# A change to a kernel

A Trainium2 kernel in raw Bass. Each change is traced through the code before it is run; then its result is given, and at the end why.

## The inputs

From the reference program:

~~~python
kernel_name = 'mk_adaln_attn_ffn_d1_seqx_r8_e2ea29'
~~~

The reference program's inputs, by name, type and shape:

~~~text
x: float32 [8, 128, 128]
fside_BxSxS_0: float32 [8, 128, 128]
itok_B_18_1004: int32 [8]
condB_tauraws: float32 [8]
cond_256: float32 [8, 32]
condB_bn2: float32 [8]
cond_1024: float32 [8, 128]
L0_cond_Wq: float32 [128, 128]
L0_cond_bq: float32 [128]
L0_cond_Wk: float32 [128, 128]
L0_cond_bk: float32 [128]
L0_cond_Wv: float32 [128, 128]
L0_cond_bv: float32 [128]
L0_cond_Wo: float32 [128, 128]
L0_cond_bo: float32 [128]
L0_cond_b_prev: float32 [1, 1, 128]
L0_cond_b_self: float32 [1, 1, 128]
L0_attn_wq: float32 [128, 128]
L0_attn_wkv: float32 [256, 128]
L0_attn_wo: float32 [128, 128]
L0_attn_gamma: float32 [128]
L0_attn_beta: float32 [128]
L0_cond2_tau_ctx: float32 []
L0_cond2_Wg: float32 [128, 256]
L0_cond2_bg: float32 [128]
L0_cond2_Wn1: float32 [32, 128]
L0_cond2_bn1: float32 [32]
L0_cond2_Wsoma: float32 [128, 128]
L0_cond2_bsoma: float32 [128]
L0_cond2_Wtemp: float32 [128, 128]
L0_cond2_btemp: float32 [128]
L0_cond2_Wout: float32 [128, 128]
L0_cond2_gamma: float32 [128]
L0_cond2_beta: float32 [128]
L0_ffn_W1: float32 [8, 128, 512]
L0_ffn_b1: float32 [8, 512]
L0_ffn_W2: float32 [8, 512, 128]
L0_ffn_b2: float32 [8, 128]
L0_ffn_Wr: float32 [128, 8]
L0_ffn_br: float32 [8]
~~~

## The kernel

This version passes the check below. Parts that the changes do not touch are left out, as marked.

~~~python
from contextlib import ExitStack
import concourse.bass as bass
from concourse import mybir
ALU = mybir.AluOpType
ACT = mybir.ActivationFunctionType
AX = mybir.AxisListType
F32 = mybir.dt.float32
BF16 = mybir.dt.bfloat16
I32 = mybir.dt.int32
U32 = mybir.dt.uint32
def fused_layer(nc, A, out):
    NB, T, D = A["x"].shape
    H = 16
    DH = D // H
    G = H // 4
    HALF = NB // 2
    HT = HALF * T
    NT = NB * T
    WINDOW = 16
    NE, _, FF = A["L0_ffn_W1"].shape
    FC = FF // 128
    ND = A["cond_1024"].shape[0]
    NH1 = A["cond_256"].shape[1]
    TILES = NT // 128 + NE - 1
    SCALE = float(DH) ** -0.5
    MASKED = -1.0e30
    EPS = 1e-5
    PRODUCTS = ((0, 1, 2, 0, 1, 0), (0, 0, 0, 1, 1, 2))
    NSLOT = len(PRODUCTS[0])
# ... lines 30 to 36 stand in the diff
        sem = lambda name: ctx.enter_context(nc.semaphore(name))
        dram = lambda name, shape, dt=F32: nc.dram_tensor(name, shape, dt).ap()
        ident = sb("ident", [128, 128])
        identb = sb("identb", [128, 128], BF16)
        bandb = sb("bandb", [128, 128], BF16)
        onesb = sb("onesb", [128, 128], BF16)
        ones_row = sb("ones_row", [1, NT], BF16)
        mask_rows = sb("mask_rows", [NB, T], BF16)
        mask_row = sb("mask_row", [1, NB, T], BF16)
        pos_rows = sb("pos_rows", [NB, T])
        len_i = sb("len_i", [NB, 1], I32)
        len_f = sb("len_f", [NB, 1])
        wqkv = sb("wqkv", [128, 3, D])
        wo = sb("wo", [128, D])
# ... lines 51 to 53 left out
        heads = sb("heads", [128, H])
# ... lines 55 to 59 left out
        s2_tok = rows[:].rearrange("p b c -> p (b c)")[:, 0:NB * D].rearrange("p (b c) -> p b c", b=NB)
        xT = sb("xT", [128, NT])
        s2T = sb("s2T", [128, NT])
        qf = sb("qf", [128, 2, HT])
        parts = sb("parts", [128, 2, 2, 3, HT], BF16)
        rest = sb("rest", [128, 2, HT])
        Qs_all = sb("Qs", [128, 2, H, HT], BF16)
        Ks_all = sb("Ks", [128, 2, H, HT], BF16)
        Qs, Ks = Qs_all[0:KROWS], Ks_all[0:KROWS]
        w_dh = sb("w_dh", [128, 2, D])
        v_self = sb("v_self", [128, NB, D])
        late = sb("late", [128, NE * D // 2 + 2 * FF])
        v_pad = sb("v_pad", [128, NB, H, 32])
        prodT = sb("prodT", [128, HT])
# ... lines 74 to 79 stand in the diff
        pv_sb = sb("pv_sb", [128, 2, 256])
        den = sb("den", [128, 2, H])
        rden = sb("rden", [128, 2, H])
        wv = sb("wv", [128, 2, D])
        attn = sb("attn", [128, 2, D])
        attnT = sb("attnT", [128, NT])
        w_raw = sb("w_raw", [128, 3, D])
        wo_raw = sb("wo_raw", [128, D])
        wB = sb("wB", [128, 3, D])
        woT = sb("woT", [128, D])
        y0T = sb("y0T", [128, NT])
        stats = sb("stats", [128, NB, 6])
        mv = sb("mv", [128, NB, 2])
        rstd = sb("rstd", [128, NB])
# ... lines 94 to 170 left out
        hsT = cut3(v_room, NB * D, 2, FF)
        ys = cut3(v_room, NB * D + 2 * FF, TILES, D)
        b_rows = t_room.bitcast(BF16)[0:KROWS, 0:NE * D].rearrange("p (e f) -> p e f", e=NE)
        W1_tile = cut3(t_room, NE * D // 2, 2, FF)
        b_raw = flat(rows, "p b c -> p (b c)")[0:NE, 0:D]
        b_rest = flat(rows, "p b c -> p (b c)")[0:NE, D:2 * D]
        xb = x_tok
        s2bT, xbT = y0T, attnT
        b_dram = dram("b_dram", (3, NE, D), BF16)
        z_dram = dram("z_dram", (TILES * 128, ROW))
        ps = [ctx.enter_context(nc.psum_tensor(f"ps{i}", [128, 512], F32)) for i in range(8)]
        MAX_BANKS, SCORE_BANKS, VALUE_BANKS = ps[0:2], ps[2:4], ps[4:6]
        ZS_CUTS = (0, 2, 7, TILES)
        zs_part = lambda i: sum(i >= c for c in ZS_CUTS[1:])
# ... lines 185 to 192 stand in the diff
        HANDOFF = [half * HALF * G + HALF * G - 1 + LAG_OUT for half in range(2)]
        WINDOW_AT = UNITS + LAG_VALUES
        LAG_WVALUES, LAG_WOUT = 2, 5
        TURNS = WINDOW_AT + UNITS + LAG_WOUT
        FRONT_AT = WINDOW_AT + HALF * G - 1 + LAG_WOUT + 6
        HIDDEN_AT = WINDOW_AT + UNITS + 1
        def handoff(t, step):
            return [half for half in range(2) if t == HANDOFF[half] + step]
        order = [("trS2_0", 6), ("trX_0", 7), ("qT_0", 0), ("kT_0", 1), ("trS2_1", 4), ("trX_1", 5), ("qT_1", 2),
                 ("kT_1", 3), ("ks_0", 7)]
        alternating = []
        for t in range(TURNS):
            if t in PREPARE:
# ... lines 206 to 211 stand in the diff
                u = t - lag
                if 0 <= u < UNITS and u % G == G - 1:
                    alternating += [f"{name}_{u // G}"]
            alternating += [f"y0T_{half}" for half in handoff(t, Y0)]
            u = t - WINDOW_AT - LAG_WOUT
            if 0 <= u < UNITS and u % G == G - 1:
                alternating += [f"y_{u // G}"]
            alternating += {FRONT_AT: ["x1T_0"], FRONT_AT + 1: ["ctxT_0"], FRONT_AT + 2: ["gate_0"],
                            HIDDEN_AT: ["h1_0"]}.get(t, [])
        alternating += ["mod_0", "x1T_1", "ctxT_1", "h1_1", "mod_1", "gate_1",
                        "tg_0", "o_0", "tg_1", "o_1", "tg_2", "oT_0", "o_2", "oT_1", "lg_0", "lg_1", "rank"]
        order += [(name, 6 + n % 2) for n, name in enumerate(alternating)]
        order += [("soma_0", 4), ("soma_1", 5)]
# ... lines 225 to 231 left out
        bank_of = lambda name: ps[job[name][0]]
        def job_wait_free(eng, name):
            bank, n = job[name]
            if n:
                eng.wait_ge(bank_read[bank], n)
        def job_full(ins, name):
            ins.then_inc(bank_full[job[name][0]], 1)
        def job_wait_full(eng, name):
            eng.wait_ge(bank_full[job[name][0]], job[name][1] + 1)
        def job_read(ins, name):
            ins.then_inc(bank_read[job[name][0]], 1)
        def job_wait_read(eng, name):
            eng.wait_ge(bank_read[job[name][0]], job[name][1] + 1)
        ld_wv = sem("ld_wv")
        ld_s2, ld_x = [sem(f"ld_s2_{i}") for i in range(2)], [sem(f"ld_x_{i}") for i in range(2)]
        ld_wa, ld_cols, ld_len = sem("ld_wa"), sem("ld_cols"), sem("ld_len")
        mask_row_in = sem("mask_row_in")
        consts_ready = sem("consts_ready")
        vpad_zero = sem("vpad_zero")
        row_ready = sem("row_ready")
        split_ready = sem("split_ready")
        ld_bqk, s2b_ready, xb_in_ready, heads_ready = sem("ld_bqk"), sem("s2b_ready"), sem("xb_in_ready"), sem("heads_ready")
        high_ready = sem("high_ready")
        stack_in = [sem(f"stack_in{i}") for i in range(2)]
        rows_in = [sem("rows_in0"), sem("rows_in1")]
        max_scores_full, max_scores_read = sem("max_scores_full"), sem("max_scores_read")
        scores_full, scores_read = sem("scores_full"), sem("scores_read")
# ... lines 259 to 264 stand in the diff
        norm_step = sem("norm_step")
        dve_step = sem("dve_step")
        pool_step = sem("pool_step")
        stack_zero = [sem(f"stack_zero{i}") for i in range(2)]
        wdh_ready = sem("wdh_ready")
        rest_ready = sem("rest_ready")
        mid_ready = sem("mid_ready")
        mask_row_ready = sem("mask_row_ready")
        ld_wb, ld_wcr, ld_c, ld_f, ld_brow = sem("ld_wb"), sem("ld_wcr"), sem("ld_c"), sem("ld_f"), sem("ld_brow")
        ld_tau, ld_braw, ld_g1, ld_blend = sem("ld_tau"), sem("ld_braw"), sem("ld_g1"), sem("ld_blend")
        window_scores_full, window_scores_read = sem("window_scores_full"), sem("window_scores_read")
        vpad_clear = sem("vpad_clear")
        shift_ready, z_scaled = sem("shift_ready"), sem("z_scaled")
        stats_ready = sem("stats_ready")
# ... lines 279 to 300 left out
        half_of = lambda b: b // HALF
        whole = lambda which, n: P[:, n, :] if which == 0 and n < 2 else qf[:, which, :]
        tokens_of = lambda batches: slice(batches[0] * T, (batches[-1] + 1) * T)
        pair_head = lambda g, j: 8 * (g // 2) + 2 * j + g % 2
        quad_head = lambda g, j: 4 * j + g
        bc_mid = lambda ap, n: ap.unsqueeze(1).broadcast_to([ap.shape[0], n, ap.shape[1]])
        bc_last = lambda ap, n: ap.unsqueeze(2).broadcast_to([ap.shape[0], ap.shape[1], n])
        block = ctx.enter_context(nc.Block())
        @block.sync
        def _(sp):
# ... lines 311 to 313 left out
                sp.dma_start(s2_tok[:, bs], A["fside_BxSxS_0"][bs].rearrange("b s c -> s b c")).then_inc(ld_s2[half], 16)
                sp.dma_start(x_tok[:, bs], A["x"][bs].rearrange("b s c -> s b c")).then_inc(ld_x[half], 16)
            tokens_in(0)
            sp.dma_start(cols[:, BPREV:BPREV + 1], A["L0_cond_b_prev"].rearrange("a b c -> c (a b)")).then_inc(ld_cols, 16)
            sp.dma_start(cols[:, BSELF:BSELF + 1], A["L0_cond_b_self"].rearrange("a b c -> c (a b)")).then_inc(ld_cols, 16)
            for i, n in ((BQ, "q"), (BK, "k")):
                sp.dma_start(cols[:, i:i + 1], A[f"L0_cond_b{n}"].rearrange("(h d o) -> d h o", d=DH, o=1),
                             allow_slow_non_contiguous=True).then_inc(ld_bqk, 16)
            tokens_in(1)
            sp.dma_start(wqkv[:, 2, :], A["L0_cond_Wv"]).then_inc(ld_wv, 16)
            sp.dma_start(tau[:, 0:1], A["L0_cond2_tau_ctx"].partition_broadcast(128)).then_inc(ld_tau, 16)
            sp.dma_start(tau[:, 1:], A["condB_tauraws"].partition_broadcast(128)).then_inc(ld_tau, 16)
            def constant_rows(half):
                sp.wait_ge(mask_row_in, 16)
# ... lines 328 to 333 stand in the diff
                    for which, stack in enumerate((Qs, Ks)):
                        sp.wait_ge((high_ready, mid_ready, split_ready)[part], 2 * n + which + 1)
                        for slot in range(NSLOT):
                            if PRODUCTS[which][slot] == part:
                                sp.dma_start(stack[2 * slot:KROWS:SPAN, half], parts[:, half, which, part, :])\
                                    .then_inc(stack_in[half], 16)
                    if n == 0 and part == 0:
                        constant_rows(0)
            sp.wait_ge(stack_zero[0], 2)
            sp.wait_ge(row_ready, 1)
            stack_up(0, 0)
            sp.dma_start(wo[:], A["L0_cond_Wo"]).then_inc(ld_wb, 16)
            sp.dma_start(w_raw[:, 0, :], A["L0_attn_wq"]).then_inc(ld_wb, 16)
            sp.dma_start(w_raw[:, 1:3, :], A["L0_attn_wkv"].rearrange("(a p) c -> p a c", a=2)).then_inc(ld_wb, 16)
# ... lines 348 to 363 left out
            sp.dma_start(wn2_raw[:], A["cond_256"]).then_inc(ld_wcr, 16)
            sp.dma_start(b1_raw[:], A["L0_ffn_b1"].rearrange("e (c p) -> (e c) p", p=128)).then_inc(ld_wcr, 16)
            for dst, n in ((bg_bc, "L0_cond2_bg"), (bn2_bc, "condB_bn2"), (gamma2, "L0_cond2_gamma"),
                           (beta2, "L0_cond2_beta"), (br_bc, "L0_ffn_br")):
                sp.dma_start(dst[:], A[n].partition_broadcast(128)).then_inc(ld_c, 16)
            sp.dma_start(cols[:, BSOMA:BSOMA + 1], col(A["L0_cond2_bsoma"])).then_inc(ld_c, 16)
            sp.dma_start(cols[:, BTEMP:BTEMP + 1], col(A["L0_cond2_btemp"])).then_inc(ld_c, 16)
            sp.dma_start(cols[0:NH1, BN1:BN1 + 1], col(A["L0_cond2_bn1"])).then_inc(ld_c, 16)
            sp.dma_start(wr[:], A["L0_ffn_Wr"]).then_inc(ld_c, 16)
            sp.dma_start(gb2[:, 0:1], col(A["L0_cond2_gamma"])).then_inc(ld_c, 16)
            sp.dma_start(gb2[:, 1:2], col(A["L0_cond2_beta"])).then_inc(ld_c, 16)
            sp.wait_ge(tile_zero, 1)
            sp.dma_start(z_dram.rearrange("(i p) c -> p i c", p=128), bc_mid(empty_row[:], TILES)).then_inc(z_zeroed, 16)
            sp.wait_ge(b_split, 3)
# ... lines 378 to 384 stand in the diff
            sp.dma_start(b_rows[0:3], b_dram).then_inc(ld_brow, 16)
            sp.wait_ge(window_scores_full, G * NB)
            sp.dma_start(W1[:], A["L0_ffn_W1"].rearrange("e d f -> d e f")).then_inc(ld_f, 16)
            sp.dma_start(W2[:], A["L0_ffn_W2"].rearrange("e (k p) d -> p e k d", p=128)).then_inc(ld_f, 16)
            sp.wait_ge(z_out, 16 * NB)
            for k in range(3):
                a, z_ = ZS_CUTS[k], ZS_CUTS[k + 1]
                sp.dma_start(zs[:, a:z_, :], z_dram[a * 128:z_ * 128].rearrange("(i p) c -> p i c", p=128))\
                    .then_inc(zs_in[k], 16)
        @block.gpsimd
        def _(pool):
            steps = [0]
            def link(ins):
                steps[0] += 1
# ... lines 399 to 403 left out
            pool.affine_select(ident[:], ident[:], pattern=[[1, 128]], compare_op=ALU.is_equal, fill=0.0,
                               base=0, channel_multiplier=-1).then_inc(consts_ready, 1)
            link(pool.memset(ones_row[:, HT:2 * HT], 0.0))
            pool.memset(ones_row[:, 0:HT], 1.0).then_inc(row_ready, 1)
            link(pool.iota(pos_rows[:], pattern=[[1, T]], base=0, channel_multiplier=0,
                           allow_small_or_imprecise_dtypes=True))
            pool.wait_ge(consts_ready, 1)
            pool.tensor_copy(identb[:], ident[:]).then_inc(consts_ready, 1)
            zero_rows(Ks, 0)
# ... lines 413 to 418 left out
            def zero_values(half):
                bs = slice(half * HALF, half * HALF + HALF)
                link(pool.memset(v_pad[:, bs], 0.0))
                link(pool.memset(v_pad[:, bs, 0:H:2, DH:DH + 1], 1.0))
                pool.memset(v_pad[:, bs, 1:H:2, 16 + DH:17 + DH], 1.0).then_inc(vpad_zero, 1)
            zero_values(0)
            zero_rows(Ks, 1)
            zero_rows(Qs, 1)
# ... lines 427 to 464 left out
            job_wait_full(pool, "trS2_1")
            pool.iota(rows[:, :, TOKEN:TOKEN + 1].bitcast(I32), pattern=[[T, NB], [0, 1]], base=0, channel_multiplier=1)\
                .then_inc(token_no, 1)
            def clear_values(half):
                pool.wait_ge(pv_done, G * HALF * (half + 1))
                bs = slice(half * HALF, half * HALF + HALF)
                for g, (a, z_) in enumerate(((DH, DH + 1), (16, 17 + DH), (0, DH + 1), (16, 16 + DH))):
                    m = pool.memset(v_pad[:, bs, g:H:G, a:z_], 0.0)
# ... lines 473 to 477 left out
            job_wait_full(pool, "trX_1")
            pool.tensor_tensor(xb[:], x_tok[:], bc_mid(beta1[:], NB), ALU.add).then_inc(xb_ready, 1)
# ... lines 480 to 488 left out
            for b in range(NB):
                k = b % NG
                pool.wait_ge(gated_ready, half_of(b) + 1)
                pool.wait_ge(mod_ready, half_of(b) + 1)
# ... lines 493 to 495 left out
                link(pool.tensor_tensor(Gb[:, k, ds, :], bc_mid(wgate[:, b, :], PD), blend[:, ds, :], ALU.mult))
                pool.tensor_tensor(Gb[:, k, ds, :], Gb[:, k, ds, :], bc_last(mod[:, b, ds], D), ALU.mult)\
                    .then_inc(blend_pool, 1)
            def norm_z(half):
                bs = slice(half * HALF, half * HALF + HALF)
                pool.wait_ge(z_scaled, half + 1)
                link(pool.tensor_tensor(z[:, bs, :], z[:, bs, :], bc_mid(gamma2[:], HALF), ALU.mult))
                pool.tensor_tensor(z[:, bs, :], z[:, bs, :], bc_mid(beta2[:], HALF), ALU.add).then_inc(z_ready, 1)
# ... lines 504 to 528 left out
        def _(pe):
            def transposes(name, src, count, wait=None):
                job_wait_free(pe, name)
                for i in range(count):
                    m = pe.transpose(bank_of(name)[:, i * 128:(i + 1) * 128], src(i), ident[:])
                job_full(m, name)
            def dense(name, lhsT, rhs, cols_, start=True):
                job_wait_free(pe, name)
                m = pe.matmul(bank_of(name)[:, 0:cols_], lhsT, rhs, start=True, stop=True)
                job_full(m, name)
            def transpose_inputs(half):
                if half == 0:
                    pe.wait_ge(consts_ready, 1)
# ... lines 542 to 545 left out
            def project_q(half):
                cs = slice(half * HT, half * HT + HT)
                pe.wait_ge(s2b_ready, half + 1)
                dense(f"qT_{half}", w_dh[:, 0, :], s2bT[:, cs], HT)
            def project_k(half):
                cs = slice(half * HT, half * HT + HT)
                pe.wait_ge(xb_in_ready, half + 1)
                dense(f"kT_{half}", w_dh[:, 1, :], xbT[:, cs], HT)
            def project_self_k(half):
                dense(f"ks_{half}", w_dh[:, 1, :], s2bT[:, half * HT:half * HT + HT], HT)
            def sum_self(half):
# ... lines 557 to 559 left out
                job_wait_free(pe, name)
                for i in range(HALF):
                    m = pe.matmul(bank_of(name)[:, i * H:(i + 1) * H], prodT[:, i * T:(i + 1) * T], heads[:],
                                  start=True, stop=True)
                job_full(m, name)
            def four_batches(name, half, src, rhs):
                job_wait_free(pe, name)
                for i in range(HALF):
                    b = half * HALF + i
                    m = pe.matmul(bank_of(name)[:, i * D:(i + 1) * D], src[:, b * T:(b + 1) * T], rhs, start=True, stop=True)
                job_full(m, name)
            def router_job():
                pe.wait_ge(wrg_ready, 1)
                pe.wait_ge(mean_ready, 1)
                job_wait_free(pe, "wR")
                bank = bank_of("wR")
                pe.matmul(bank[:, 0:NE], mean_mat[:], wr_g[:], start=True, stop=True)
                m = pe.matmul(bank[:, NE:2 * NE], gb2[:, 1:2].broadcast_to([128, 128]), wr[:], start=True, stop=True)
                job_full(m, "wR")
            def stacked(stack, b, h):
                return stack[:, half_of(b), h, (b % HALF) * T:(b % HALF + 1) * T]
            def scores_max(b, g):
                u = b * G + g
                if u == 0:
# ... lines 584 to 590 stand in the diff
                for j in range(4):
                    h = 4 * g + j
# ... lines 593 to 601 stand in the diff
                if u >= 2:
                    pe.wait_ge(scores_read, u - 1)
# ... lines 604 to 611 stand in the diff
                pe.wait_ge(scores_read, u + 1)
                if u == 0:
                    job_wait_read(pe, "trS2_1")
                    job_wait_read(pe, "trX_1")
                if g == 0:
                    job_wait_read(pe, f"vp_{half_of(b)}")
                    if b >= 2:
                        pe.wait_ge(pv_read, b - 1)
                for j in range(4):
                    m = pe.matmul(VALUE_BANKS[b % 2][32 * j:32 * j + 32, g // 2 * T:(g // 2 + 1) * T],
                                  v_pad[:, b, pair_head(g, j), :], P[:, u % 3, j * T:(j + 1) * T],
                                  start=(g % 2 == 0), stop=(g % 2 == 1))
                m.then_inc(pv_done, 1)
            def wide(name, lhsT, rhs):
                dense(name, lhsT, rhs, HT)
            def project_window_y(half):
                job_wait_read(pe, f"attnT_{half * HALF + HALF - 1}")
                wide(f"y0T_{half}", wo[:], attnT[:, half * HT:half * HT + HT])
            def project_window_qk(half):
                job_wait_read(pe, "wB")
                job_wait_read(pe, f"y0T_{half}")
                wide(f"bq_{half}", wB[:, 0, :], y0T[:, half * HT:half * HT + HT])
                wide(f"bk_{half}", wB[:, 1, :], y0T[:, half * HT:half * HT + HT])
            def project_window_v(half):
                four_batches(f"bv_{half}", half, y0T, wB[:, 2, :])
            def spread_blend(part):
                name = f"bl_{part}"
                job_wait_free(pe, name)
                for i in range(ND // 2):
                    d = part * (ND // 2) + i
                    m = pe.matmul(bank_of(name)[:, i * D:(i + 1) * D], bl_col[:, d:d + 1].broadcast_to([128, 128]), ident[:],
                                  start=True, stop=True)
                job_full(m, name)
            def weight_job(i):
                if i == 1:
# ... lines 647 to 649 left out
                    job_wait_free(pe, "blT")
                    job_full(pe.transpose(bank_of("blT")[:, 0:ND], blend_raw[:], ident[0:ND, 0:ND]), "blT")
                if i == 2:
                    job_wait_free(pe, "wO")
                    bank = bank_of("wO")
                    pe.transpose(bank[:, 0:128], wo_raw[:], ident[:])
                    pe.matmul(bank[:, 128:256], cols[:, BV:BV + 1].broadcast_to([128, 128]), wo[:], start=True, stop=False)
                    pe.matmul(bank[:, 128:256], ident[:], bo_bc[:], start=False, stop=True)
                    pe.matmul(bank[:, 256:257], wo[:], cols[:, BV:BV + 1], start=True, stop=False)
                    job_full(pe.matmul(bank[:, 256:257], ident[:], cols[:, BO:BO + 1], start=False, stop=True), "wO")
# ... lines 660 to 666 left out
                if i == 4:
                    job_wait_free(pe, "wC2")
# ... lines 669 to 672 left out
                    job_full(pe.transpose(bank[:, 256:256 + NE * FC], b1_raw[:], ident[0:NE * FC, 0:NE * FC]), "wC2")
# ... lines 674 to 686 left out
                    job_wait_read(pe, f"trS2_{half}")
                    four_batches(name, half, s2T, wqkv[:, 2, :])
            transpose_inputs(0)
            pe.wait_ge(wdh_ready, 2)
            project_q(0)
            project_k(0)
            transpose_inputs(1)
            project_q(1)
            project_k(1)
            project_self_k(0)
            def window_scores(b, g):
                u = b * G + g
                if u == 0:
                    pe.wait_ge(max_scores_read, G * NB)
# ... lines 701 to 707 stand in the diff
                pe.matmul(bank[:, :], identb[:], bc_mid(bandb[:], 4), start=True, stop=False)
                for j in range(4):
                    h = quad_head(g, j)
                    m = pe.matmul(bank[:, j * T:(j + 1) * T], stacked(Ks, b, h), stacked(Qs, b, h), start=False,
                                  stop=(j == 3))
                m.then_inc(window_scores_full, 1)
            def window_values(b, g):
                u = b * G + g
                pe.wait_ge(window_scores_read, u + 1)
                if g == 0:
                    job_wait_read(pe, f"bv_{half_of(b)}")
                    pe.wait_ge(pv_read, NB + b - 1)
                for j in range(4):
                    m = pe.matmul(VALUE_BANKS[b % 2][32 * j:32 * j + 32, 0:T], v_pad[:, b, quad_head(g, j), :],
                                  P[:, (UNITS + u) % 3, j * T:(j + 1) * T], start=(g == 0), stop=(g == G - 1))
                m.then_inc(pv_done, 1)
            def window_out(b):
# ... lines 725 to 728 left out
                job_wait_free(pe, name)
                o = bank_of(name)[:, 0:D]
                pe.matmul(o, attnT[:, b * T:(b + 1) * T], wo[:], start=True, stop=False)
                job_full(pe.matmul(o, pv_sb[:, b % 2, 0:T], woT[:], start=False, stop=True), name)
            def by_batch(name, half, lhsT, rhs, n, batches=None):
                job_wait_free(pe, name)
# ... lines 735 to 738 left out
                job_full(m, name)
            tok = lambda src: lambda b: src[:, b * T:(b + 1) * T]
# ... lines 741 to 743 left out
            def context(half):
                if half == 0:
                    pe.wait_ge(ema_ready, 1)
                by_batch(f"ctxT_{half}", half, [lambda b: x1[:, b, :]], [ema[:, 0, :]], T)
            def hidden(half):
# ... lines 749 to 753 left out
                job_wait_free(pe, name)
                job_full(pe.matmul(bank_of(name)[0:NH1, :], wn1T[:], x1T[:, half * HT:half * HT + HT],
# ... lines 756 to 762 left out
            def soma(half):
                wide(f"soma_{half}", wC[:, 2, :], x1T[:, half * HT:half * HT + HT])
            def traces(b):
                pe.wait_ge(blend_vector, b + 1)
                pe.wait_ge(blend_pool, b + 1)
                if b == 0:
                    pe.wait_ge(window_scores_read, UNITS)
                group = [b in batches for batches in GROUPS].index(True)
                i = b - GROUPS[group][0]
                for d in range(ND):
                    m = pe.matmul(ps[group][:, i * T:(i + 1) * T], Gb[:, b % NG, d, :],
# ... lines 774 to 782 left out
            for t in range(TURNS):
                if t < UNITS:
                    scores_max(t // G, t % G)
                if t in PREPARE:
                    prepare(PREPARE[t])
                if t % G == 2:
                    weight_job(t // G)
                u = t - LAG_SCORES
                if 0 <= u < UNITS:
                    scores(u // G, u % G)
                u = t - LAG_VALUES
                if 0 <= u < UNITS:
                    values(u // G, u % G)
                u = t - WINDOW_AT
                if 0 <= u < UNITS:
                    window_scores(u // G, u % G)
# ... lines 799 to 804 stand in the diff
                    project_window_v(half)
                u = t - LAG_PVTR
                if 0 <= u < UNITS and u % G == G - 1:
                    b = u // G
                    pe.wait_ge(pv_read, b + 1)
                    transposes(f"pvtr_{b}", lambda k: pv_sb[:, b % 2, k * 128:(k + 1) * 128], 2)
                u = t - LAG_OUT
                if 0 <= u < UNITS and u % G == G - 1:
                    b = u // G
                    pe.wait_ge(attn_ready, b + 1)
                    transposes(f"attnT_{b}", lambda k: attn[:, b % 2, :], 1)
                for half in handoff(t, Y0):
                    project_window_y(half)
                u = t - WINDOW_AT - LAG_WOUT
                if 0 <= u < UNITS and u % G == G - 1:
# ... lines 820 to 861 left out
            job_wait_free(pe, "rank")
# ... lines 863 to 871 left out
            job_full(m, "rank")
# ... lines 873 to 876 left out
            for i in range(TILES + 2):
# ... lines 878 to 892 left out
                if i >= 2:
# ... lines 894 to 899 left out
                    pe.matmul(o, onesb[0:KROWS, :], b_rows[:, bass.ds(e, 1), :].rearrange("p a f -> p (a f)"),
# ... lines 901 to 907 left out
        def _(act):
            def split_high(name, which, n, bias=None):
                job_wait_full(act, name)
                if n:
                    act.wait_ge(rest_ready, 2 * (n - 1) + which + 1)
                if n >= 2:
                    act.wait_ge(stack_in[n % 2], 16 * 2 * NSLOT)
                bank = bank_of(name)
                add = {} if bias is None else {"bias": bias}
                act.activation(parts[:, n % 2, which, 0, :], bank[:, 0:HT], ACT.Identity, **add).then_inc(high_ready, 1)
                job_read(act.activation(whole(which, n), bank[:, 0:HT], ACT.Identity, **add), name)
            def split_middle(which, n):
                act.wait_ge(rest_ready, 2 * n + which + 1)
                act.copy(parts[:, n % 2, which, 1, :], rest[:, which, :]).then_inc(mid_ready, 1)
# ... lines 922 to 925 left out
            for i in range(2):
                act.copy(w_dh[:, i, :].rearrange("p (d h) -> p d h", h=H),
                         wqkv[:, i, :].rearrange("p (h d) -> p d h", d=DH)).then_inc(wdh_ready, 1)
            def plain_inputs(half):
                cs = slice(half * HT, half * HT + HT)
                for name, dst, ready in ((f"trS2_{half}", s2T, s2b_ready), (f"trX_{half}", xT, xb_in_ready)):
                    act.wait_ge(ready, half + 1)
                    job_wait_full(act, name)
                    job_read(act.copy(dst[:, cs], bank_of(name)[:, 0:HT]), name)
# ... lines 935 to 941 left out
            def evac_self_v(half):
                name = f"vs_{half}"
                job_wait_full(act, name)
                bs = slice(half * HALF, half * HALF + HALF)
                job_read(act.copy(v_self[:, bs, :].rearrange("p b c -> p (b c)"), bank_of(name)[:, :]), name)
            def evac_prev_v(half):
                name = f"vp_{half}"
                bs = slice(half * HALF, half * HALF + HALF)
                job_wait_full(act, name)
                act.wait_ge(vpad_zero, half + 1)
                src = bank_of(name)[:, :].rearrange("p (b h d) -> p b h d", b=HALF, d=DH)
                for odd in range(2):
                    m = act.copy(v_pad[:, bs, odd:H:2, 16 * odd:16 * odd + DH], src[:, :, odd:H:2, :])
                job_read(m, name)
            def evac_blend(part):
                name = f"bl_{part}"
                job_wait_full(act, name)
                ds = slice(part * (ND // 2), (part + 1) * (ND // 2))
                job_read(act.copy(blend[:, ds, :].rearrange("p d c -> p (d c)"), bank_of(name)[:, :]), name)
            def weight_copies(i):
                if i == 1:
                    job_wait_full(act, "wB")
# ... lines 964 to 966 left out
                    act.copy(wB[:, 0, :].rearrange(dh, d=DH), bank[:, 0:128].rearrange(hd, d=DH))
                    act.copy(wB[:, 1, :].rearrange(dh, d=DH), kv[:, :, 0:DH])
                    job_read(act.copy(wB[:, 2, :].rearrange(hd, d=DH), kv[:, :, DH:]), "wB")
                if i == 2:
                    job_wait_full(act, "wO")
                    bank = bank_of("wO")
                    act.copy(woT[:], bank[:, 0:D])
                    act.copy(bo_bc[:], bank[:, 128:256])
                    job_read(act.copy(cols[:, BOV:BOV + 1], bank[:, 256:257]), "wO")
                if i == 3:
                    job_wait_full(act, "wC1")
                    job_read(act.copy(wC[:, 0:4, :].rearrange("p g c -> p (g c)"), bank_of("wC1")[:, :]), "wC1")
                    evac_blend(0)
                if i == 4:
                    job_wait_full(act, "wC2")
                    bank = bank_of("wC2")
                    act.copy(wC[:, 4, :], bank[:, 0:128])
                    act.copy(wn1T[:], bank[:, 128:128 + NH1])
                    act.copy(wn2T[:], bank[0:NH1, 160:160 + ND])
                    job_read(act.copy(b1T[:].rearrange("p e c -> p (e c)"), bank[:, 256:256 + NE * FC]), "wC2")
                    evac_blend(1)
            def weights_of(u):
                act.wait_ge(scores_full, u + 1)
                if u == 0:
                    job_wait_read(act, "ks_0")
                    job_wait_read(act, "ks_1")
# ... lines 993 to 998 stand in the diff
                if half == 0:
                    job_wait_read(act, "wO")
                job_read(act.activation(y0T[:, half * HT:half * HT + HT], bank_of(name)[:, :], ACT.Identity,
                                        bias=cols[:, BOV:BOV + 1]), name)
            def split_window_high(half):
                split_high(f"bq_{half}", 0, 2 + half)
                split_high(f"bk_{half}", 1, 2 + half)
            def split_window_middle(half):
                split_middle(0, 2 + half)
                split_middle(1, 2 + half)
            def window_weights(u):
                act.wait_ge(window_scores_full, u + 1)
                act.wait_ge(pv_done, UNITS + u - 2)
                act.activation(P[:, (UNITS + u) % 3, :], ps[u % 4][:, :], ACT.Sigmoid, scale=SCALE).then_inc(window_scores_read, 1)
            def window_pv(b):
                act.wait_ge(pv_done, G * (NB + b + 1))
                if b >= 2:
                    job_wait_full(act, f"y_{b-2}")
                else:
                    job_wait_full(act, f"pvtr_{NB-2+b}")
                act.copy(pv_sb[:, b % 2, 0:T], VALUE_BANKS[b % 2][:, 0:T]).then_inc(pv_read, 1)
            def evac(name, dst, rows=128):
                job_wait_full(act, name)
                job_read(act.copy(dst, bank_of(name)[0:rows, 0:HT]), name)
            cut = lambda buf, half: buf[:, half * HT:half * HT + HT]
            def gelu(name, buf, rows, bias, half):
                job_wait_full(act, name)
                job_read(act.activation(cut(buf, half), bank_of(name)[0:rows, :], ACT.Gelu,
# ... lines 1027 to 1033 left out
                job_wait_read(act, f"mod_{half}")
                act.activation(mod[:, bs, :], mod[:, bs, :], ACT.Sigmoid).then_inc(mod_sig, 1)
            act.wait_ge(tau_abs, 1)
            act.activation(tau2[:], tau2[:], ACT.Exp, scale=-1.0).then_inc(tau_exp, 1)
            act.wait_ge(tau_exp, 1)
            act.activation(tau2[:], tau2[:], ACT.Ln, bias=1.0).then_inc(tau_exp, 1)
            for t in range(TURNS):
                for half, name in ((int(n[-1]), n[:2]) for n in (PREPARE.get(t - 1),) if n):
                    if name == "vp":
                        evac_prev_v(half)
                    if name == "vs":
                        evac_self_v(half)
                if t >= G and t % G == 0 and t <= UNITS:
                    b = t // G - 1
                    act.wait_ge(sshift_ready, b + 1)
                    act.activation(w_self[:, b, :], sshift[:, b, :], ACT.Exp, scale=SCALE).then_inc(wself_ready, 1)
# ... lines 1050 to 1055 stand in the diff
                if 0 <= u < UNITS and u % G == G - 1:
                    b = u // G
                    act.wait_ge(pv_done, G * (b + 1))
                    if b >= 2:
                        job_wait_full(act, f"pvtr_{b-2}")
                    act.copy(pv_sb[:, b % 2, :], VALUE_BANKS[b % 2][:, 0:2 * T]).then_inc(pv_read, 1)
                if t == EMA_AT:
                    act.wait_ge(tau_ready, 1)
                    act.wait_ge(diff_ready, 1)
                d = t - EMA_AT
                if 0 <= d <= ND:
                    m = act.activation(ema[:, d, :], diff[:], ACT.Exp, scale=tau2[:, d:d + 1])
                    if d == ND:
                        m.then_inc(ema_exp, 1)
# ... lines 1070 to 1073 left out
                if 0 <= u < UNITS:
# ... lines 1075 to 1079 left out
                u = t - LAG_OUT
                if 0 <= u < UNITS and u % G == G - 1:
                    b = u // G
                    job_wait_full(act, f"attnT_{b}")
                    job_read(act.copy(attnT[:, b * T:(b + 1) * T], bank_of(f"attnT_{b}")[:, 0:T]), f"attnT_{b}")
# ... lines 1085 to 1087 left out
                if 0 <= u < UNITS - 1 and u % G == G - 1:
# ... lines 1089 to 1106 left out
            def evac_traces(group):
                act.wait_ge(blend_used, GROUPS[group][-1] + 1)
                cs = tokens_of(GROUPS[group])
                act.copy(tempT[:, cs], ps[group][:, 0:cs.stop - cs.start]).then_inc(traces_read, 1)
            def output_gate(group):
                name = f"tg_{group}"
                cs = tokens_of(GROUPS[group])
                job_wait_full(act, name)
                job_read(act.activation(gateT[:, cs], bank_of(name)[:, 0:cs.stop - cs.start], ACT.Sigmoid,
                                        bias=cols[:, BTEMP:BTEMP + 1]), name)
            def evac_output(group):
                name = f"o_{group}"
                batches = GROUPS[group]
                job_wait_full(act, name)
                job_read(act.copy(o_raw[:, batches[0]:batches[-1] + 1, :].rearrange("p b c -> p (b c)"),
# ... lines 1122 to 1152 left out
        def _(dve):
# ... lines 1154 to 1158 left out
            def link_job(ins, name):
                job_read(ins, name)
                job_wait_read(dve, name)
            def evac_transposes(name, dst):
                job_wait_full(dve, name)
                job_read(dve.tensor_copy(dst, bank_of(name)[:, 0:HT]), name)
            dve.memset(Qs[:, 0].bitcast(F32), 0.0).then_inc(stack_zero[0], 1)
            def biased_input(name, half, dst, bias, ready):
                job_wait_full(dve, f"{name}_{half}")
                dve.tensor_scalar(dst[:, half * HT:half * HT + HT], bank_of(f"{name}_{half}")[:, 0:HT],
# ... lines 1169 to 1172 left out
            dve.wait_ge(consts_ready, 1)
            dve.tensor_reduce(heads[:], ident[:].rearrange("p (d h) -> p h d", h=H), AX.X, ALU.add).then_inc(heads_ready, 1)
# ... lines 1175 to 1189 left out
            def self_product(half):
                name = f"ks_{half}"
                job_wait_full(dve, name)
                if half:
                    job_wait_read(dve, "self_0")
                job_read(dve.scalar_tensor_tensor(prodT[:], bank_of(name)[:, 0:HT], cols[:, BK:BK + 1], whole(0, half),
                                                  ALU.add, ALU.mult), name)
            def self_scores(half):
                name = f"self_{half}"
                bs = slice(half * HALF, half * HALF + HALF)
                job_wait_full(dve, name)
                link_job(dve.tensor_copy(s_self[:, bs, :].rearrange("p b h -> p (b h)"), bank_of(name)[:, 0:HALF * H]), name)
# ... lines 1202 to 1218 left out
            def shift(b):
                dve.wait_ge(max_scores_read, G * (b + 1))
                link(dve.tensor_tensor(mx[:, b, :], mx[:, b, :], s_self[:, b, :], ALU.max))
                link(dve.tensor_scalar(negm[:, b, :], mx[:, b, :], -1.0, None, ALU.mult), negm_ready)
                dve.tensor_tensor(sshift[:, b, :], s_self[:, b, :], negm[:, b, :], ALU.add).then_inc(sshift_ready, 1)
            def normalise(b, step):
                name = f"pvtr_{b}"
                k = b % 2
                pvt = bank_of(name)[:, 0:H * 16].rearrange("p (h e) -> p h e", e=16)
                hd = lambda ap: ap.rearrange("p (h d) -> p h d", d=DH)
                if step == 0:
                    dve.wait_ge(wself_ready, b + 1)
                    if b % HALF == 0:
                        job_wait_read(dve, f"vs_{half_of(b)}")
                    dve.tensor_tensor(hd(wv[:, k, :]), hd(v_self[:, b, :]), bc_last(w_self[:, b, :], DH), ALU.mult)\
                        .then_inc(norm_step, 1)
                    job_wait_full(dve, name)
                    dve.tensor_tensor(den[:, k, :], pvt[:, :, DH], w_self[:, b, :], ALU.add).then_inc(norm_step, 1)
                if step == 1:
                    dve.wait_ge(norm_step, 3 * b + 2)
                    dve.reciprocal(rden[:, k, :], den[:, k, :]).then_inc(norm_step, 1)
                    job_read(dve.tensor_tensor(hd(wv[:, k, :]), pvt[:, :, 0:DH], hd(wv[:, k, :]), ALU.add), name)
# ... lines 1241 to 1245 left out
            def small_constants(i):
                if i == 1:
                    job_wait_full(dve, "blT")
                    link(dve.tensor_reduce(bl_one[:], bank_of("blT")[:, 0:ND], AX.X, ALU.max))
                    job_read(dve.tensor_scalar(bl_col[:], bank_of("blT")[:, 0:ND], bl_one[:, 0:1], None, ALU.subtract), "blT")
# ... lines 1251 to 1257 left out
                if i == 6:
                    job_wait_full(dve, "wR")
                    dve.tensor_tensor(br_bc[:], bank_of("wR")[:, NE:2 * NE], br_bc[:], ALU.add)
                    job_read(dve.tensor_tensor(wr_g[:], wr_g[:], bank_of("wR")[:, 0:NE], ALU.subtract), "wR")
# ... lines 1262 to 1264 left out
            def window_v(half):
                name = f"bv_{half}"
                job_wait_full(dve, name)
                dve.wait_ge(vpad_clear, half + 1)
                src = bank_of(name)[:, :].rearrange("p (b h d) -> p b h d", b=HALF, d=DH)
                for g in range(G):
                    m = dve.tensor_copy(v_pad[:, half * HALF:half * HALF + HALF, g:H:G, g * DH:(g + 1) * DH],
                                        src[:, :, g:H:G, :])
                job_read(m, name)
# ... lines 1274 to 1277 left out
            def norm_half(n, buf, half, gamma, into, addend, done):
# ... lines 1279 to 1284 left out
                link(dve.tensor_tensor(buf[:, bs, :], buf[:, bs, :], bc_mid(gamma[:], HALF), ALU.mult))
                link(dve.tensor_tensor(into[:, bs, :], buf[:, bs, :], addend, ALU.add), done)
            def residual(b):
# ... lines 1288 to 1290 left out
                job_wait_full(dve, name)
# ... lines 1292 to 1298 left out
            def gate_sums(half):
                name = f"gate_{half}"
                bs = slice(half * HALF, half * HALF + HALF)
                job_wait_full(dve, name)
                job_read(dve.tensor_tensor(wgate[:, bs, :], bank_of(name)[:, :].rearrange("p (b c) -> p b c", b=HALF),
                                           bc_mid(bg_bc[:], HALF), ALU.add), name)
            def mod_sums(half):
                bs = slice(half * HALF, half * HALF + HALF)
                name = f"mod_{half}"
                job_wait_full(dve, name)
                job_read(dve.tensor_tensor(mod[:, bs, :], bank_of(name)[:, 0:HALF * ND].rearrange("p (b c) -> p b c", b=HALF),
                                           bc_mid(bn2_bc[:], HALF), ALU.add), name)
# ... lines 1311 to 1318 left out
            def blended(b):
                if b % HALF == 0:
                    dve.wait_ge(gated_ready, half_of(b) + 1)
                    dve.wait_ge(mod_ready, half_of(b) + 1)
# ... lines 1323 to 1328 left out
            def gated_soma(group):
                cs = tokens_of(GROUPS[group])
                job_wait_read(dve, f"tg_{group}")
                job_wait_read(dve, f"soma_{half_of(GROUPS[group][0])}")
                dve.tensor_tensor(gateT[:, cs], gateT[:, cs], somaT[:, cs], ALU.mult).then_inc(gated_soma_ready, 1)
            for t in range(TURNS + 1):
                if t < UNITS:
# ... lines 1336 to 1356 left out
                for step in range(3):
                    u = t - LAG_PVTR - step
                    if 0 <= u < UNITS and u % G == G - 1:
                        normalise(u // G, step)
                if t == WINDOW_AT + LAG_WVALUES + UNITS:
                    dve.wait_ge(pv_done, G * 2 * NB)
                    dve.wait_ge(pv_read, 2 * NB - 1)
                    job_wait_full(dve, f"y_{NB-3}")
                    dve.tensor_copy(pv_sb[:, (NB - 1) % 2, 0:T], VALUE_BANKS[(NB - 1) % 2][:, 0:T]).then_inc(pv_read, 1)
                u = t - WINDOW_AT - LAG_WOUT - 1
                if 0 <= u < UNITS and u % G == G - 1:
# ... lines 1368 to 1398 left out
            for half in range(2):
# ... lines 1400 to 1404 left out
                job_wait_full(dve, name)
                link_job(dve.tensor_tensor(lg[:, bs, :], bank_of(name)[:, 0:HALF * NE].rearrange("p (b c) -> p b c", b=HALF),
                                           bc_last(rstd[:, bs], NE), ALU.mult), name)
            link(dve.tensor_tensor(lg[:], lg[:], bc_mid(br_bc[:], NB), ALU.add))
# ... lines 1409 to 1412 left out
            link(dve.tensor_tensor(cand[:], cand[:], bc_mid(em8[:], NB), ALU.mult))
# ... lines 1414 to 1416 left out
            job_wait_full(dve, "rank")
            bank = bank_of("rank")
            W = NB * NE
            link(dve.tensor_tensor(cmp[:], bc_last(bank[:, W:W + NE], NB), bc_mid(k128[:], NE), ALU.is_gt))
            link(dve.tensor_reduce(tiles_e[:], cmp[:], AX.X, ALU.add))
            link(dve.tensor_tensor(cmp[:], tri8[:], bc_mid(tiles_e[:], NE), ALU.mult))
# ... lines 1423 to 1426 left out
            link_job(dve.scalar_tensor_tensor(cand[:], bc_mid(excl[:], NB), 128.0,
# ... lines 1428 to 1432 left out
            link(dve.tensor_tensor(tmap_c[:], bc_mid(incl[0:1, :], TILES), bc_last(tile_no[:], NE), ALU.is_le))
# ... lines 1434 to 1472 left out
~~~

## The check

Each version is built for the chip and then run in the instruction-level simulator with its race detector on. The run must end, and the outputs must be finite and agree with the reference within bounds. A version can fail by a data race, a semaphore race, a deadlock, NaN or inf, wrong values, a read of memory that it has not written, or a refusal by the build. The simulator fills memory that was never written with NaN and refuses most reads of bytes that still belong to an earlier tile. The race detector takes semaphore waits and drains, with what follows from them, as order. Queue order serves between TensorE's matmuls and transposes, except in the row-tile case below; on another engine it does not order a compute instruction's write after an earlier compute instruction's read, whatever the distance. It also counts as data races, when nothing orders them, two engines on one PSUM bank and 32-partition quadrant, reads included; two matmuls from different row tiles of one tiling mode into one bank and quadrant; and two Pool instructions in which different Q7 cores both read or both write the same 16 partitions, the cores being counted from each operand's start partition. A wait on an engine's compute instruction covers its earlier compute instructions. Most reads of SBUF or PSUM bytes last written under another tensor's name are refused, padding included.

## Change 1, to the kernel above

~~~diff
--- before.py
+++ after.py
@@ -30,7 +30,7 @@
     NPROD = NSLOT * DH
     KROWS = 96
     SPAN = KROWS // DH
-    RMASK = KROWS - 1
+    RMASK, RSHIFT = KROWS - 1, KROWS - 3
     ctx = ExitStack()
     with ctx:
         sb = lambda name, shape, dt=F32: ctx.enter_context(nc.sbuf_tensor("t_" + name, shape, dt))
@@ -74,6 +74,7 @@
         s_self = sb("s_self", [128, NB, H])
         mx = sb("mx", [128, NB, H])
         negm = sb("negm", [128, NB, H], BF16)
+        negmT = sb("negmT", [H, NB, T], BF16)
         sshift = sb("sshift", [128, NB, H])
         w_self = sb("w_self", [128, NB, H])
         P = sb("P", [128, 3, 512])
@@ -185,8 +186,9 @@
         UNITS = G * NB
         PD = 2
         GROUPS = (range(0, HALF), range(HALF, NB - 1), range(NB - 1, NB))
-        LAG_SCORES, LAG_VALUES = 5, 7
-        LAG_PVTR, LAG_OUT = 9, 12
+        LAG_SCORES, LAG_VALUES = 8, 10
+        LAG_PVTR, LAG_OUT = 12, 15
+        NEGM_AT = G
         EMA_AT = 3 * G
         PREPARE = {0: "self_0", 1: "vp_0", 2: "vs_0", 3: "ks_1", 7: "self_1", 8: "vp_1", 9: "vs_1"}
         Y0, QK, VW = 1, 2, 5
@@ -206,6 +208,8 @@
                 alternating += [PREPARE[t]]
             if t % G == 2:
                 alternating += {1: ["wB", "blT"], 2: ["wO"], 3: ["wC1", "bl_0"], 4: ["wC2", "bl_1"], 6: ["wR"]}.get(t // G, [])
+            if t >= NEGM_AT and t % G == 0 and t <= UNITS:
+                alternating += [f"negm_{t // G - 1}"]
             alternating += [f"{name}_{half}" for half in handoff(t, QK) for name in ("bq", "bk")]
             alternating += [f"bv_{half}" for half in handoff(t, VW)]
             for lag, name in ((LAG_PVTR, "pvtr"), (LAG_OUT, "attnT")):
@@ -259,6 +263,7 @@
         pv_read = sem("pv_read")
         pv_done = sem("pv_done")
         negm_ready = sem("negm_ready")
+        shift_in = [sem(f"shift_in{i}") for i in range(2)]
         wself_ready = sem("wself_ready")
         sshift_ready = sem("sshift_ready")
         attn_ready = sem("attn_ready")
@@ -328,6 +333,7 @@
                 row = mask_row[:, half * HALF:half * HALF + HALF, :].rearrange("o b t -> o (b t)")
                 sp.dma_start(Ks[RMASK:KROWS, half], bc_mid(row, H)).then_inc(rows_in[half], 16)
                 sp.dma_start(Qs[RMASK:KROWS, half], bc_mid(ones_row[:, 0:HT], H)).then_inc(rows_in[half], 16)
+                sp.dma_start(Ks[RSHIFT:RSHIFT + 1, half], bc_mid(ones_row[:, 0:HT], H)).then_inc(rows_in[half], 16)
             def stack_up(att, half):
                 n = 2 * att + half
                 for part in range(3):
@@ -378,7 +384,8 @@
             sp.dma_start(b_dram.rearrange("q e f -> e q f"), b_parts[:]).then_inc(b_out, 16)
             for half in range(2):
                 sp.wait_ge(scores_full, G * HALF * (half + 1))
-                sp.dma_start(Qs[RMASK:KROWS, half], bc_mid(ones_row[:, HT:2 * HT], H)).then_inc(stack_in[half], 16)
+                for row in (RMASK, RSHIFT):
+                    sp.dma_start(Qs[row:row + 1, half], bc_mid(ones_row[:, HT:2 * HT], H)).then_inc(stack_in[half], 16)
                 stack_up(1, half)
             sp.wait_ge(b_out, 16)
             sp.wait_ge(brow_zero, 1)
@@ -584,7 +591,7 @@
                     job_wait_read(pe, "qT_0")
                     job_wait_read(pe, "kT_0")
                 if b % HALF == 0 and g == 0:
-                    pe.wait_ge(rows_in[half_of(b)], 32)
+                    pe.wait_ge(rows_in[half_of(b)], 48)
                     pe.wait_ge(stack_in[half_of(b)], 16 * 2 * NSLOT)
                 if u >= 2:
                     pe.wait_ge(max_scores_read, u - 1)
@@ -593,9 +600,16 @@
                     m = pe.matmul(MAX_BANKS[u % 2][:, j * T:(j + 1) * T], stacked(Qs, b, h), stacked(Ks, b, h),
                                   start=True, stop=True)
                 m.then_inc(max_scores_full, 1)
+            def turn_shift(b):
+                name = f"negm_{b}"
+                pe.wait_ge(negm_ready, b + 1)
+                if b == 0:
+                    pe.wait_ge(consts_ready, 2)
+                job_wait_free(pe, name)
+                job_full(pe.matmul(bank_of(name)[0:H, 0:T], negm[:, b, :], identb[:], start=True, stop=True), name)
             def scores(b, g):
                 u = b * G + g
-                pe.wait_ge(negm_ready, b + 1)
+                pe.wait_ge(shift_in[b % 2], 16 * (b // 2 + 1))
                 if u == 0:
                     job_wait_read(pe, "qT_1")
                     job_wait_read(pe, "kT_1")
@@ -604,8 +618,7 @@
                 for j in range(4):
                     h = pair_head(g, j)
                     o = SCORE_BANKS[u % 2][:, j * T:(j + 1) * T]
-                    pe.matmul(o, stacked(Ks, b, h), stacked(Qs, b, h), start=True, stop=False)
-                    m = pe.matmul(o, negm[:, b, h:h + 1].broadcast_to([128, 128]), identb[:], start=False, stop=True)
+                    m = pe.matmul(o, stacked(Ks, b, h), stacked(Qs, b, h), start=True, stop=True)
                 m.then_inc(scores_full, 1)
             def values(b, g):
                 u = b * G + g
@@ -701,7 +714,7 @@
                     pe.wait_ge(scores_read, G * NB)
                     pe.wait_ge(band_ready, 1)
                 if b % HALF == 0 and g == 0:
-                    pe.wait_ge(stack_in[half_of(b)], 16 * (4 * NSLOT + 1))
+                    pe.wait_ge(stack_in[half_of(b)], 16 * (4 * NSLOT + 2))
                 if u >= 4:
                     pe.wait_ge(window_scores_read, u - 3)
                 bank = ps[u % 4]
@@ -799,6 +812,8 @@
                 u = t - WINDOW_AT - LAG_WVALUES
                 if 0 <= u < UNITS:
                     window_values(u // G, u % G)
+                if t >= NEGM_AT and t % G == 0 and t <= UNITS:
+                    turn_shift(t // G - 1)
                 for half in handoff(t, QK):
                     project_window_qk(half)
                 for half in handoff(t, VW):
@@ -993,6 +1008,15 @@
                 if u >= 3:
                     act.wait_ge(pv_done, u - 2)
                 act.activation(P[:, u % 3, :], SCORE_BANKS[u % 2][:, :], ACT.Exp, scale=SCALE).then_inc(scores_read, 1)
+            def shift_row(b):
+                name = f"negm_{b}"
+                job_wait_full(act, name)
+                job_read(act.copy(negmT[:, b, :], bank_of(name)[0:H, 0:T]), name)
+                job_wait_read(act, name)
+                if b >= 2:
+                    act.wait_ge(shift_in[b % 2], 16 * (b // 2))
+                act.dma_start(Qs[RSHIFT:RSHIFT + 1, half_of(b), :, (b % HALF) * T:(b % HALF + 1) * T], negmT[:, b, :])\
+                    .then_inc(shift_in[b % 2], 16)
             def evac_y0T(half):
                 name = f"y0T_{half}"
                 job_wait_full(act, name)
@@ -1050,6 +1074,8 @@
                 u = t - LAG_SCORES
                 if t % G == 3:
                     weight_copies(t // G)
+                if t >= NEGM_AT and t % G == 0 and t <= UNITS:
+                    shift_row(t // G - 1)
                 if 0 <= u < UNITS:
                     weights_of(u)
                 u = t - LAG_VALUES - 1
~~~

### Trace

1. The hunks in order.
   - `RSHIFT = KROWS - 3`: a new row of the stacks.
   - `negmT` [H, NB, T] BF16: a small SBUF tensor.
   - `LAG_SCORES, LAG_VALUES` 5, 7 become 8, 10; `LAG_PVTR, LAG_OUT` 9, 12 become 12, 15; `NEGM_AT = G`.
   - Jobs `negm_b` enter `alternating`, so PSUM banks 6 and 7.
   - Semaphores `shift_in[0..1]`.
   - SP writes ones into row RSHIFT of Ks (`rows_in`), and zeros into rows RMASK and RSHIFT of Qs before attention 2 (`stack_in`).
   - `scores_max` waits for 48 on `rows_in`; `window_scores` waits for `4 * NSLOT + 2`.
   - `turn_shift(b)` on PE: negm against identb into bank 6 or 7.
   - `scores` waits on `shift_in` and drops the second matmul.
   - `shift_row(b)` on ACT: copy into negmT, then DMA into Qs.
   - Calls of both are added to the PE and ACT turn loops.

2. Sizes. H = 16 and G = 4. `evac_prev_v` reads a whole 512-column bank as HALF × D, and the operands that pair D with T use 128 partitions, so HALF = 4, NB = 8, T = 128, HT = 512 and UNITS = 32. DH = 8, so SPAN = 12. Slots use rows 2*slot + 12*d, all even. RMASK = 95 and RSHIFT = 93 are odd, so row 93 collides with no slot. Closed.

3. Does the new row compute the old term? The old term added, at [k, q], the sum over q' of negm[q', h] * ident[q', q], which is negm[q, h]. The new one multiplies Ks[93] = 1 by Qs[93, h, q]. `turn_shift` gives out[h, q] = negm[q, h] from BF16 operands with an identity, and the copy back to BF16 is exact. The DMA moves [16, 128] into [1, 16, 128], the same element order; `stack_up` likewise reshapes [128, HT] into [8, 16, HT]. The values agree.

4. Is Qs[93] still zero when `scores_max(b)` reads it? The DMA for b writes only batch b's tokens. It follows `negm_b` full, which follows `negm_ready` b+1, which follows `dve.wait_ge(max_scores_read, G * (b + 1))`. The maxima of batch b are therefore finished, and batch b+1 has other columns. Closed by that wait.

5. Semaphore counts. `rows_in[half]` gets three DMAs, 48. `stack_in[half]` gets 12 DMAs, then 2, then 12: 26 = 4*6 + 2 before window scores. `shift_in[b % 2]`: b = 0 waits for 16, b = 2 for 32, b = 7 for 64; `act.wait_ge(shift_in[b % 2], 16 * (b // 2))` lets only one DMA of a parity fly at once. The zeroing of Qs[93] follows `scores_full` 16 or 32, and those scores waited for the shifts of all batches of the half. Closed.

6. Does the issue order on PE follow `alternating`? Per turn the list has PREPARE, weights, negm, bq/bk, bv, pvtr, attnT, y0T. The PE loop has the same sequence for these jobs. The order agrees. `negm_b` comes at t = 4b+4 and `scores(b, 0)` at t = 4b+8, so the shift precedes its use.

7. First trips of the shared banks. The list runs self_0 (6), vp_0 (7), vs_0 (6), ks_1 (7), negm_0 (6) at t = 4. PE needs vs_0 read, which ACT does at t = 3. Then at t = 6 come wB (7), blT (6); t = 7 self_1 (7); t = 8 vp_1 (6), negm_1 (7); t = 9 vs_1 (6); t = 10 wO (7); t = 12 negm_2 (6). wB is read by `weight_copies(1)` at ACT turn 7, and vp_1 at ACT turn 9 ahead of the other work there. vs_1 is read at ACT turn 10, before negm_2. No cycle appears so far. The placement of `shift(b)` on DVE is left out.

8. Middle trip. The lags moved by 3, which is not a multiple of G = 4, so their phase against `t % G` changed. With t = 14: `weight_job(3)` adds wC1 (7), bl_0 (6). With t = 15: u = 15 - 12 = 3, so pvtr_0 (7). ACT turn 15 runs `weight_copies(3)` and frees both. With t = 16: negm_3 (6). With t = 18: 18 % 4 = 2 gives `weight_job(4)`, so wC2 (7), bl_1 (6). In that same turn u = 18 - LAG_OUT = 3 gives attnT_0 (7), directly behind bl_1 in the list.

9. Can attnT_0 get its bank? `transposes` begins with `job_wait_free(pe, name)`, that is `eng.wait_ge(bank_read[bank], n)` with every earlier job of bank 7 counted. The one just before is wC2. Its read increment is on ACT, in `weight_copies` under `if i == 4:`, the copy into b1T with `job_read(..., "wC2")`. The ACT loop calls it under `if t % G == 3: weight_copies(t // G)`, so i = 4 at t = 19.

10. Does ACT reach turn 19 first? At ACT turn 18, `u = t - LAG_OUT` is 3, `u % G == G - 1` holds, and b = 0. ACT then executes `job_wait_full(act, "attnT_0")`, a wait on `bank_full` of bank 7. That count is raised only when PE finishes attnT_0. The cycle is: ACT turn 18 waits for attnT_0; PE's attnT_0 waits for the read of wC2; that read stands in ACT turn 19, behind the wait. The ACT queue is strict FIFO by the Trainium skill's TensorE page, and PE completes matmuls in program order, so neither passes.

11. Could the parity or another reader open the cycle? The jobs are wC2, bl_1, attnT_0 consecutively, and banks are `6 + n % 2`, so wC2 and attnT_0 share a bank whatever precedes them. Lines 225 to 231, which number the jobs, are left out, but the helpers require a per-bank count. wC2's read increment is printed only on ACT. With the old lag 12, attnT_0 fell at t = 15, where ACT runs the copies of that turn's pending weight jobs before the attnT wait; that order held because the phase was 3. With 15 the phase is 2, one turn before the copies.

12. The remaining place, `negm_7` at t = 32, follows pvtr_4 and y0T_0 and waits for pvtr_4's read, which DVE does in its turn 32 in `normalise` step 1. The printed lines close that one.

13. Forecast. The new row, its DMA order and its counts close. The shifted lags create a circular wait between PE and ACT at turn 18 over one bank, on every schedule since both queues are fixed. The run should stop there without finishing, ahead of any numeric comparison; no race was found before it.

Verdict before the run: it deadlocks (chance of passing: 4 in 100).

### Result

The version deadlocked.

~~~text
DeadlockException: Deadlock detected!
simulate(): machine quiescent with 41 timeline(s) still parked — deadlock:
  core 0 I-145: parked on SemWait { wait: SyncWait { sync_type: semaphore, id: 140, ant_name: Some("scores_full"), wait_mode: sem_ge_imm, wait_value: Some(16), wait_reg: None }, receive_overhead_ns: 0 }
  core 0 I-252: parked on SemWait { wait: SyncWait { sync_type: semaphore, id: 182, ant_name: Some("ema_exp"), wait_mode: sem_ge_imm, wait_value: Some(1), wait_reg: None }, receive_overhead_ns: 35 }
  core 0 I-2841: parked on SemWait { wait: SyncWait { sync_type: semaphore, id: 107, ant_name: Some("bank_full7"), wait_mode: sem_ge_imm, wait_value: Some(12), wait_reg: None }, receive_overhead_ns: 8 }
[cut]
~~~

## Trying a fix

Steps 8 to 10 name this cycle. `bank_full7` at 12 is ACT's wait for attnT_0, the twelfth job of bank 7, counted from trX_0; `scores_full` 16 (SP) and `ema_exp` 1 only follow. Lags four above the old ones restore the phase against `weight_copies`.

~~~diff
--- before.py
+++ after.py
@@ -187,6 +187,6 @@
         PD = 2
         GROUPS = (range(0, HALF), range(HALF, NB - 1), range(NB - 1, NB))
-        LAG_SCORES, LAG_VALUES = 8, 10
-        LAG_PVTR, LAG_OUT = 12, 15
+        LAG_SCORES, LAG_VALUES = 9, 11
+        LAG_PVTR, LAG_OUT = 13, 16
         NEGM_AT = G
         EMA_AT = 3 * G
~~~

attnT_0 moves to turn 19, where ACT runs `weight_copies(4)` before its wait, and every later window lag keeps its old distance and phase. New risks: pvtr_b now follows negm_{b+3} in one turn, so the left-out call of `shift` must likely precede `normalise` on DVE, and the last values of the first half now follow wR in turn 26. Listed bank waits otherwise close. Chance of passing: 80 in 100.

The patched version passed the check.

The pass confirms that the new turns order every read before the waits that need it, and that the left-out DVE order, guessed in the forecast, allows them; the patched version was not run on a chip. The patch cures the fault and keeps the new row. It gives up the shorter lags: each of the four stages starts one turn later. `LAG_OUT` alone at 16 would also put attnT_0 in turn 19, but no run tested that.

## Why change 1 failed

The deciding rule comes from the code: a circular wait on semaphores between in-order queues cannot end. The Trainium skill's page on debugging hangs lists unsatisfiable waits as a cause, so a chip would hang too (not run).

Before the change attnT_0 fell in turn 15, a turn of phase 3, where ACT runs the pending weight copies ahead of its wait for attnT.

The trace in hindsight. The forecast was right. Steps 8 to 10 decided it, and they hold. Step 11 left open how the omitted lines number the jobs; the value in the message settles it. Step 12 closed negm_7 although part of the DVE turn loop is left out. The failing run stopped before that turn, and the patched version passed with negm_7 still in turn 32, but with pvtr_4 moved there too, so it does not test that step's order. The sizes in step 2 were inferred, and SP's wait agrees with G * HALF = 4 * 4.

To carry over. When a pipeline lag changes, even by a multiple of the loop's period, recompute which turn each job lands in, and check that every engine frees a shared bank before it waits for the bank's next job.
